# Two attention layers, each followed by top-k routed experts, over token tiles

A Trainium2 kernel in raw Bass, and a series of changes to it. Each change is traced through the code, then its result is given.

The kernel handles `TILES` tiles of 512 tokens: attention over a context, sixteen first experts, a second attention of sixteen heads, and eight second experts of four 128-row chunks each. Every engine runs the same step list, in which `woven` mixes the second experts of tile t (part "B") with the other steps of tile t + 1 (part "A"). The tensor engine fills eight PSUM banks, and the scalar and vector engines empty them; `full[b]` and `free[b]` count the fills and the releases of each bank. Other semaphores, such as `th1_ready`, `s0_ready`, `exp_done` and `route_ready`, order the SBUF buffers, several of which rotate over two or three slots. The pool engine does the hi/lo splits, part of the layer norms and the scaling of the softmax, and the sync engine issues the tile loads and the stores.

## The inputs

The reference program's inputs, by name, type and shape:

~~~text
x: float32 [128, 64, 128]
ctx_1024: float32 [128, 64, 128]
L0_xattn_Wq: float32 [128, 512]
L0_xattn_Wk: float32 [128, 512]
L0_xattn_Wv: float32 [128, 512]
L0_xattn_Wo: float32 [512, 128]
L0_xattn_bo: float32 [128]
L0_ffn_scale: float32 [128]
L0_ffn_gate_w: float32 [16, 128]
L0_ffn_gate_b: float32 [16]
L0_ffn_mlp1_w: float32 [16, 256, 128]
L0_ffn_mlp1_b: float32 [16, 256]
L0_ffn_mlp2_w: float32 [16, 128, 128]
L0_ffn_mlp2_b: float32 [16, 128]
L1_xattn_Wq: float32 [128, 128]
L1_xattn_Wk: float32 [128, 128]
L1_xattn_Wv: float32 [128, 128]
L1_xattn_Wo: float32 [128, 128]
L1_xattn_bo: float32 [128]
L1_ffn_choice: float32 [8, 128]
L1_ffn_W1: float32 [8, 128, 512]
L1_ffn_W2: float32 [8, 512, 128]
~~~

## The kernel

This version passes the check below. Parts that the changes do not touch are left out, as marked.

~~~python
from contextlib import ExitStack
import concourse.bass as bass
from concourse import mybir
F32 = mybir.dt.float32
F32R = mybir.dt.float32r
ALU = mybir.AluOpType
ACT = mybir.ActivationFunctionType
AX = mybir.AxisListType
P = 128
D = 128
SEQ = 64
TILE = 512
SUBS = TILE // P
ROWS = TILE // SEQ
H0, DH0 = 8, 64
H1, DH1 = 16, 8
E0, K0 = 16, 4
E1, K1, F1 = 8, 2, 512
C1 = F1 // P
EPS = 1e-5
ALPHA, LIMIT = 1.702, 7.0
LOW = -3.0e38
COST = dict(k0=640, v0=900, k1=880, v1=900, T=500, S0=900, PT0=500, PV0=900, gate=500, rT=900, rb=900,
            h0=640, y0=870, q1=880, S1=1800, PT1=1000, PV1=1500, oT=500, wo=900, h1=640, y1=870)
def attention_and_first_experts():
    steps = [("ctx_split", 0), ("ln_stats", 1), ("ln_apply", 1)]
    for j in range(H0):
        steps += [("k0", j), ("v0", j)]
        if j == 3:
            steps += [("T", 1)]
    for j in range(SUBS + 3):
        if 0 <= j - 2 < SUBS:
            steps += [("PT0", j - 2)]
        if j < SUBS:
            steps += [("S0", j), ("sub0", j)]
        if 0 <= j - 1 < SUBS:
            steps += [("norm0", j - 1)]
        if 0 <= j - 3 < SUBS:
            steps += [("PV0", j - 3)]
    steps += [("res0", 0), ("ln_stats", 2), ("k1", 0), ("ln_apply", 2), ("T", 2), ("gate", 0)]
    steps += [("route_a", 0), ("h0", 0), ("route_b", 0), ("h0", 1), ("route_c", 0), ("s0", 0), ("rT", 0),
              ("rb", 0)]
    for e in range(2, E0 + 3):
        if e < E0:
            steps += [("h0", e)]
        if e - 1 < E0:
            steps += [("s0", e - 1)]
        if e - 2 < E0:
            steps += [("y0", e - 2)]
        if 0 <= e - 3 < E0:
            steps += [("acc0", e - 3)]
    steps += [("ln_stats", 3), ("ln_apply", 3), ("v1", 0), ("v1", 1), ("T", 3), ("q1", 0)]
    for j in range(SUBS + 3):
        if 0 <= j - 2 < SUBS:
            steps += [("PT1", j - 2)]
        if j < SUBS:
            steps += [("S1", j), ("sub1", j)]
        if 0 <= j - 1 < SUBS:
            steps += [("norm1", j - 1)]
        if 0 <= j - 3 < SUBS:
            steps += [("PV1", j - 3)]
    steps += [("oT", 0), ("wo", 0), ("res1", 0), ("ln_stats", 4), ("ln_apply", 4), ("T", 4), ("gate", 1),
              ("route_a", 1), ("route_b", 1), ("route_c", 1)]
    return steps
def second_experts():
    steps = []
    for j in range(E1 * C1 + 2):
        if j < E1 * C1:
            steps += [("h1", j), ("s1", j)]
        if j >= 2:
            steps += [("y1", j - 2)]
            if (j - 2) % C1 == C1 - 1:
                steps += [("acc1", (j - 2) // C1)]
    return steps + [("store", 0)]
def woven(a, b, lead):
    total_a = sum(COST.get(n, 0) for n, _ in a) - lead
    total_b = sum(COST.get(n, 0) for n, _ in b)
    out, done_a, done_b, at = [], -lead, 0, 0
    for name, j in a:
        out.append(("A", name, j))
        done_a += COST.get(name, 0)
        while at < len(b) and done_b * total_a <= done_a * total_b and done_a > 0:
            out.append(("B", *b[at]))
            done_b += COST.get(b[at][0], 0)
            at += 1
    return out + [("B", *s) for s in b[at:]]
A_STEPS = attention_and_first_experts()
B_STEPS = second_experts()
WOVEN = woven(A_STEPS, B_STEPS, 4000)
def banks_of(name, j):
    if name in ("k0", "h0"):
        return [j % 2]
    if name in ("v0", "y0"):
        return [2 + j % 2]
    if name == "v1":
        return [1 + j]
    if name in ("k1", "q1", "gate", "oT"):
        return [0]
    if name in ("rT", "wo"):
        return [1]
    if name == "rb":
        return [2]
    if name == "T":
        return [4]
    if name == "S0":
        return [j % 2]
    if name == "PT0":
        return [2 + j % 2]
    if name == "S1":
        return [0, 1]
    if name == "PT1":
        return [2, 3]
    if name in ("PV0", "PV1"):
        return [4] if j == SUBS - 1 else []
    if name == "h1":
        return [5 + j % 2]
    if name == "y1":
        return [7] if j % C1 == C1 - 1 else []
    return []
ROUTE_STEPS, POOL_STEPS = 8, 9
USES = {b: [s for s in A_STEPS + B_STEPS if b in banks_of(*s)] for b in range(8)}
def use(bank, name, j, t):
    return t * len(USES[bank]) + USES[bank].index((name, j)) + 1
def xffn_kernel(nc, x, ctxT, wq0T, wk0T, wv0T, wo0, bo0, scale0, gw0T, gb0, w10T, b10, w20T, b20,
                wq1T, wk1T, wv1T, wo1T, bo1, gw1T, w11, w21, out):
    TILES = x.shape[0]
    with ExitStack() as ctx:
        def sb(name, shape, dt=F32):
            return ctx.enter_context(nc.sbuf_tensor(name, shape, dt))
        def sem(name):
            return ctx.enter_context(nc.semaphore(name))
# ... lines 132 to 158 left out
        in1_hi = sb("in1_hi", [P, TILE], F32R)
        in1_lo = sb("in1_lo", [P, TILE], F32R)
        x_in = sb("x_in", [P, SUBS, D])
        x1 = sb("x1", [P, SUBS, D])
        x3 = sb("x3", [P, SUBS, D])
        acc = sb("acc", [P, SUBS, D])
        z = sb("z", [P, SUBS, D])
        tz = sb("tz", [P, SUBS, D])
        zT = sb("zT", [P, TILE])
        kp = sb("kp", [P, H0, TILE])
        vp = sb("vp", [P, ROWS, TILE])
        Kb = sb("Kb", [P, H1, TILE])
        ex = sb("ex", [P, 2, 2 * TILE])
        pt = sb("pt", [P, 2, 2 * TILE])
        th1 = sb("th1", [P, 2, TILE])
        s1 = sb("s1", [P, 3, TILE])
        g0, th0, s0 = vp[:, 0:2, :], vp[:, 2:4, :], vp[:, 4:6, :]
        V1, qT, o1 = kp[:, 0:2, :], kp[:, 2, :], kp[:, 3, :]
        oT, kT = kp[:, 4, :], vp[:, 6, :]
        rT = vp[0:E0, 7, :]
        raw11, raw10 = Kb[:, 0:8, :], Kb[:, 8:12, :]
        st = sb("st", [P, SUBS, 6])
        mv = sb("mv", [P, SUBS, 2])
        ve = sb("ve", [P, SUBS])
        rstd = sb("rstd", [P, SUBS])
        ms = sb("ms", [P, SUBS])
        rt = sb("rt", [P, SUBS])
        mx = sb("mx", [P, 2, H1])
        sm = sb("sm", [P, 2, H1])
        ri = sb("ri", [P, 2, H1])
        gl0 = sb("gl0", [P, SUBS, E0 + 8 - K0])
        gl1 = sb("gl1", [P, SUBS, E1 + 8 - K1])
        m8 = sb("m8", [P, SUBS, 8])
        mt0 = sb("mt0", [P, SUBS, 8])
        mt1 = sb("mt1", [P, SUBS, 8])
        rep = sb("rep", [P, SUBS, E0 + 8])
        gd = sb("gd", [P, SUBS, E0])
        msk = sb("msk", [P, SUBS, E0])
        gs = sb("gs", [P, SUBS])
        gr = sb("gr", [P, SUBS])
        r0 = sb("r0", [P, SUBS, E0])
        r1 = sb("r1", [P, SUBS, E1])
        ps01 = ctx.enter_context(nc.psum_tensor("ps01", [P, 2, TILE], F32))
        ps23 = ctx.enter_context(nc.psum_tensor("ps23", [P, 2, TILE], F32))
        ps4 = ctx.enter_context(nc.psum_tensor("ps4", [P, TILE], F32))
        ps56 = ctx.enter_context(nc.psum_tensor("ps56", [P, 2, TILE], F32))
        ps7 = ctx.enter_context(nc.psum_tensor("ps7", [P, TILE], F32))
        BANK = [ps01[:, 0, :], ps01[:, 1, :], ps23[:, 0, :], ps23[:, 1, :], ps4[:, :],
                ps56[:, 0, :], ps56[:, 1, :], ps7[:, :]]
        full = [sem(f"full{b}") for b in range(8)]
        free = [sem(f"free{b}") for b in range(8)]
        loaded = {n: sem(f"loaded_{n}") for n in ("qk0", "vo0", "w1s", "w10", "w11", "small", "w20", "w21")}
        x_loaded, ctx_loaded, stored = sem("x_loaded"), sem("ctx_loaded"), sem("stored")
        banded = sem("banded")
        pool_drained = sem("pool_drained")
        waited_apart = sem("waited_apart")
        consts = sem("consts")
        prep_products = sem("prep_products")
        prep_a = sem("prep_a")
        prep_v = sem("prep_v")
        prep_g = sem("prep_g")
        bn_done = sem("bn_done")
        var_ready = sem("var_ready")
        pool_step = sem("pool_step")
        rstd_ready = sem("rstd_ready")
# ... lines 224 to 237 left out
        th0_ready = sem("th0_ready")
        s0_ready = sem("s0_ready")
        th1_ready = sem("th1_ready")
        SOFT = 2 * SUBS
        def at_least(eng, s, value):
            if not isinstance(value, int) or value > 0:
                eng.wait_ge(s, value)
        def wait_full(eng, b, name, j, t):
            eng.wait_ge(full[b], use(b, name, j, t))
        def wait_emptied(eng, b, name, j, t):
            at_least(eng, free[b], use(b, name, j, t))
        def wait_free(eng, b, name, j, t):
            at_least(eng, free[b], use(b, name, j, t) - 1)
        def wait_apart(eng, s, value):
            eng.wait_ge(s, value)
            eng.sem_inc(waited_apart, 1)
        def first(t):
            return isinstance(t, int) and t == 0
        def one(t):
            return slice(t, t + 1) if isinstance(t, int) else bass.ds(t, 1)
        def tiles(eng, step):
            for name, j in A_STEPS:
                step(name, j, 0)
            for part, name, j in WOVEN:
                step(name, j, 1 if part == "A" else 0)
            with eng.Fori(1, TILES - 2) as i:
                for part, name, j in WOVEN:
                    step(name, j, i + 1 if part == "A" else i)
            for part, name, j in WOVEN:
                step(name, j, TILES - 1 if part == "A" else TILES - 2)
            for name, j in B_STEPS:
                step(name, j, TILES - 1)
        block = ctx.enter_context(nc.Block())
        @block.sync
        def _(sp):
            def load_tile(t):
                sp.dma_start(ctx_t[:, :], ctxT[one(t)].rearrange("o p n -> (o p) n")).then_inc(ctx_loaded, 16)
                sp.dma_start(x_in[:, :, :], x[one(t)].rearrange("o p s d -> (o p) s d")).then_inc(x_loaded, 16)
            sp.dma_start(ex[0:DH0, 0, :], wk0T).then_inc(loaded["qk0"], 16)
            sp.dma_start(ex[0:DH0, 1, :], wq0T).then_inc(loaded["qk0"], 16)
            sp.dma_start(pt[0:DH0, 0, :], wv0T).then_inc(loaded["vo0"], 16)
            sp.dma_start(pt[0:DH0, 1, :], wo0).then_inc(loaded["vo0"], 16)
# ... lines 280 to 290 left out
            sp.dma_start(w20[:, :, :], w20T).then_inc(loaded["w20"], 16)
            sp.dma_start(w21_sb[:, :, :], w21).then_inc(loaded["w21"], 16)
            def step(name, j, t):
                if name == "k1":
# ... lines 295 to 303 left out
                elif name == "store":
                    wait_emptied(sp, 7, "y1", E1 * C1 - 1, t)
                    sp.dma_start(out[one(t)].rearrange("o p s d -> (o p) s d"), acc[:, :, :]).then_inc(stored, 16)
            tiles(sp, step)
            sp.wait_ge(stored, 16 * TILES)
        @block.tensor
        def _(pe):
            def mm3(dst, l_hi, l_lo, r_hi, r_lo):
                pe.matmul(dst, l_hi, r_lo, start=True, stop=False)
                pe.matmul(dst, l_lo, r_hi, start=False, stop=False)
                return pe.matmul(dst, l_hi, r_hi, start=False, stop=True)
# ... lines 315 to 325 left out
            mm.then_inc(prep_products, 1)
            pe.wait_ge(consts, 1)
            def step(name, j, t):
                if name == "k0":
# ... lines 330 to 336 left out
                elif name == "v0":
# ... lines 338 to 342 left out
                    pe.matmul(BANK[b][0:SEQ, :], row, Cw[:, 0, :, :], start=True, stop=True)
                    pe.matmul(BANK[b][SEQ:P, :], row, Cw[:, 1, :, :], start=True, stop=True).then_inc(full[b], 1)
                elif name == "k1":
                    if first(t):
# ... lines 347 to 356 left out
                elif name == "S0":
                    b = j % 2
                    if j == 0:
                        wait_emptied(pe, 4, "T", 1, t)
                        wait_emptied(pe, 1, "k0", H0 - 1, t)
                    wait_free(pe, b, name, j, t)
                    for r in range(2):
                        tok = slice(P * j + SEQ * r, P * j + SEQ * r + SEQ)
                        mm = pe.matmul(BANK[b][SEQ * r:SEQ * r + SEQ, :], zT[:, tok], kp[:, :, tok],
                                       start=True, stop=True)
                    mm.then_inc(full[b], 1)
                elif name == "PT0":
                    b = 2 + j % 2
                    pe.wait_ge(prob_ready, SOFT * t + j + 1)
                    wait_free(pe, b, name, j, t)
                    for i in range(H0 // 2):
                        mm = pe.transpose(BANK[b][:, P * i:P * i + P], ex[:, j % 2, P * i:P * i + P], ident[:, :])
                    mm.then_inc(full[b], 1)
                elif name == "PV0":
                    wait_emptied(pe, 2 + j % 2, "PT0", j, t)
                    if j == 0:
                        wait_free(pe, 4, name, SUBS - 1, t)
                    for i in range(H0 // 2):
                        for r in range(2):
                            mm = pe.matmul(BANK[4][SEQ * r:SEQ * r + SEQ, P * j:P * j + P],
                                           pt[:, j % 2, P * i + SEQ * r:P * i + SEQ * r + SEQ],
                                           vp[:, 2 * j + r, P * i:P * i + P],
                                           start=(i == 0), stop=(i == H0 // 2 - 1), skip_group_check=True)
                    if j == SUBS - 1:
                        mm.then_inc(full[4], 1)
                elif name == "gate":
                    wait_emptied(pe, 4, "T", 4 if j else 2, t)
                    wait_free(pe, 0, name, j, t)
                    if first(t) and j == 0:
# ... lines 391 to 417 left out
                elif name == "y0":
                    b = 2 + j % 2
                    pe.wait_ge(s0_ready, E0 * t + j + 1)
                    wait_free(pe, b, name, j, t)
                    if first(t) and j == 0:
# ... lines 423 to 441 left out
                elif name == "S1":
                    if j == 0:
                        wait_emptied(pe, 0, "q1", 0, t)
                        pe.wait_ge(banded, 16 * H1 * (t + 1))
                    for b in range(2):
                        wait_free(pe, b, name, j, t)
                        for r in range(2):
                            tok = slice(P * j + SEQ * r, P * j + SEQ * r + SEQ)
                            mm = pe.matmul(BANK[b][SEQ * r:SEQ * r + SEQ, :], qT[:, tok], Kb[:, 8 * b:8 * b + 8, tok],
                                           start=True, stop=True)
                        mm.then_inc(full[b], 1)
                elif name == "PT1":
                    pe.wait_ge(prob_ready, SOFT * t + SUBS + j + 1)
                    for b in (2, 3):
                        wait_free(pe, b, name, j, t)
                        for i in range(4):
                            col = P * (4 * (b - 2) + i)
                            mm = pe.transpose(BANK[b][:, P * i:P * i + P], ex[:, j % 2, col:col + P], ident[:, :])
                        mm.then_inc(full[b], 1)
                elif name == "PV1":
                    wait_emptied(pe, 3, "PT1", j, t)
                    if j == 0:
                        wait_free(pe, 4, name, SUBS - 1, t)
                    for i in range(H1 // 2):
                        for r in range(2):
                            row = 2 * j + r
# ... lines 468 to 474 left out
                elif name == "oT":
                    wait_emptied(pe, 4, "PV1", SUBS - 1, t)
                    wait_free(pe, 0, name, j, t)
                    for s in range(SUBS):
# ... lines 479 to 492 left out
                    mm3(BANK[b], w11_hi[:, j, :], w11_lo[:, j, :], in1_hi[:, :], in1_lo[:, :]).then_inc(full[b], 1)
                elif name == "y1":
                    c = j % C1
                    wait_emptied(pe, 5 + j % 2, "h1", j, t)
                    if c == 0:
                        wait_free(pe, 7, name, j + C1 - 1, t)
                    if first(t) and j == 0:
                        pe.wait_ge(prep_a, 4)
                    for s in range(SUBS):
                        mm = pe.matmul(BANK[7][:, P * s:P * s + P], s1[:, j % 3, P * s:P * s + P], w21_sb[:, j, :],
                                       start=(c == 0 and s == 0), stop=(c == C1 - 1), skip_group_check=True)
                    if c == C1 - 1:
                        mm.then_inc(full[7], 1)
            tiles(pe, step)
        @block.scalar
        def _(act):
            act.wait_ge(prep_products, 1)
            act.activation(A_hi[:, :, :], ps01[:, :, :].rearrange("p a (b d) -> p (a b) d", d=D), ACT.Copy,
                           scale=DH0 ** -0.5).then_inc(prep_a, 1)
            act.wait_ge(prep_products, 2)
            act.activation(Cw[:, :, :, :], ps23[:, :, :].rearrange("p a (b d) -> p a b d", d=D),
                           ACT.Copy).then_inc(prep_a, 1)
            def copy_out(b, dst, name, j, t, **how):
                wait_full(act, b, name, j, t)
                act.activation(dst, BANK[b], ACT.Copy, **how).then_inc(free[b], 1)
            def step(name, j, t):
                if name == "k0":
# ... lines 520 to 522 left out
                elif name == "k1":
                    copy_out(0, kT, name, j, t)
                    if first(t):
# ... lines 526 to 528 left out
                        act.wait_ge(loaded["w21"], 16)
                        act.activation(w21_sb[:, :, :], w21_sb[:, :, :], ACT.Copy, scale=0.5).then_inc(prep_a, 1)
                elif name == "T":
                    if j == 1:
                        at_least(act, split_ready, 3 * t)
                    copy_out(4, zT[:, :], name, j, t, **({"scale": scale_c[:, 0:1]} if j == 2 else {}))
                elif name in ("sub0", "sub1"):
# ... lines 536 to 539 left out
                    else:
                        wait_emptied(act, 1, "S1", j, t)
                        e = ex[:, n, :]
                    act.activation(e, e, ACT.Exp).then_inc(exp_done, 1)
                elif name == "PT0":
                    copy_out(2 + j % 2, pt[:, j % 2, 0:TILE], name, j, t)
# ... lines 546 to 552 left out
                elif name == "rT":
                    wait_full(act, 1, name, j, t)
                    act.activation(rT, BANK[1][0:E0, :], ACT.Copy).then_inc(free[1], 1)
                elif name == "h0":
                    wait_emptied(act, j % 2, name, j, t)
                    act.activation(th0[:, j % 2, :], g0[:, j % 2, :], ACT.Tanh, scale=ALPHA / 2)\
                       .then_inc(th0_ready, 1)
                elif name == "v1":
                    copy_out(1 + j, V1[:, j, :], name, j, t)
                elif name == "q1":
                    copy_out(0, qT, name, j, t, scale=DH1 ** -0.5)
                elif name == "PV1" and j == SUBS - 1:
                    copy_out(4, o1, name, j, t)
                elif name == "oT":
                    copy_out(0, oT, name, j, t)
                elif name == "h1":
                    wait_full(act, 5 + j % 2, name, j, t)
                    act.activation(th1[:, j % 2, :], BANK[5 + j % 2], ACT.Tanh, scale=0.5).then_inc(th1_ready, 1)
            tiles(act, step)
        @block.vector
        def _(dve):
            dve.wait_ge(prep_a, 1)
            dve.scalar_tensor_tensor(out=A_lo[:, :, :], in0=ps01[:, :, :].rearrange("p a (b d) -> p (a b) d", d=D),
                                     scalar=DH0 ** -0.5, in1=A_hi[:, :, :].bitcast(F32), op0=ALU.mult,
                                     op1=ALU.subtract).then_inc(prep_v, 1)
            def softmax_shift(b, heads, e, name, j, t, n):
                wait_full(dve, b, name, j, t)
                s = BANK[b].rearrange("p (h m) -> p h m", h=8)
                m = mx[:, j % 2, 8 * (b if heads == H1 else 0):][:, 0:8]
                dve.tensor_reduce(m, s, AX.X, ALU.max).then_inc(max_done, 1)
                dve.wait_ge(max_done, n)
                dve.tensor_tensor(e.rearrange("p (h m) -> p h m", h=8), s,
                                  m.unsqueeze(2).to_broadcast([P, 8, SEQ]), ALU.subtract).then_inc(free[b], 1)
            def step(name, j, t):
                if name == "ln_stats":
# ... lines 588 to 603 left out
                elif name == "ln_apply":
# ... lines 605 to 616 left out
                    if first(t) and j == 1:
# ... lines 618 to 627 left out
                        ins.then_inc(prep_v, 1)
                elif name == "sub0":
                    softmax_shift(j % 2, H0, ex[:, j % 2, 0:TILE], "S0", j, t, 3 * SUBS * t + j + 1)
                elif name == "sub1":
                    for b in range(2):
                        softmax_shift(b, H1, ex[:, j % 2, TILE * b:TILE * b + TILE], "S1", j, t,
                                      3 * SUBS * t + SUBS + 2 * j + b + 1)
                elif name in ("norm0", "norm1"):
                    h, k = (H0, j) if name == "norm0" else (H1, SUBS + j)
                    n = SOFT * t + k + 1
                    dve.wait_ge(exp_done, n)
                    dve.tensor_reduce(sm[:, j % 2, 0:h], ex[:, j % 2, 0:SEQ * h].rearrange("p (h m) -> p h m", h=h),
                                      AX.X, ALU.add).then_inc(sum_done, 1)
                    dve.wait_ge(sum_done, n)
                    dve.reciprocal(ri[:, j % 2, 0:h], sm[:, j % 2, 0:h]).then_inc(inv_done, 1)
                elif name == "res0":
                    wait_full(dve, 4, "PV0", SUBS - 1, t)
                    dve.wait_ge(bias_added, 2 * t + 1)
                    flat = x1[:, :, :].rearrange("p s d -> p (s d)")
                    dve.tensor_tensor(flat, BANK[4], flat, ALU.add).then_inc(free[4], 1)
                elif name == "res1":
                    wait_full(dve, 1, "wo", 0, t)
                    dve.wait_ge(bias_added, 2 * t + 2)
                    flat = x3[:, :, :].rearrange("p s d -> p (s d)")
                    dve.tensor_tensor(flat, BANK[1], flat, ALU.add).then_inc(free[1], 1)
                elif name == "rb":
                    wait_full(dve, 2, name, j, t)
                    dve.wait_ge(x1z_ready, t + 1)
                    flat = x1[:, :, :].rearrange("p s d -> p (s d)")
                    dve.tensor_tensor(flat, BANK[2], flat, ALU.add).then_inc(free[2], 1)
                elif name == "route_a":
                    n, k, gl, mt = (E1, K1, gl1, mt1) if j else (E0, K0, gl0, mt0)
                    r = ROUTE_STEPS * (2 * t + j)
                    wait_full(dve, 0, "gate", j, t)
                    got = BANK[0][:, 0:SUBS * n].rearrange("p (s e) -> p s e", s=SUBS)
                    if j:
                        dve.tensor_copy(gl[:, :, 0:n], got).then_inc(free[0], 1)
                    else:
                        dve.tensor_tensor(gl[:, :, 0:n], got, gb0_b[:, :].unsqueeze(1).to_broadcast([P, SUBS, n]),
                                          ALU.add).then_inc(free[0], 1)
                    dve.wait_ge(consts, 1)
                    wait_emptied(dve, 0, "gate", j, t)
                    for s in range(SUBS):
                        ins = dve.max(m8[:, s, :], gl[:, s, 0:n])
# ... lines 672 to 687 left out
                elif name == "route_c":
# ... lines 689 to 691 left out
                    dve.wait_ge(route_step, r + 5)
                    dve.tensor_tensor(msk[:, :, 0:n], gd[:, :, 0:n], msk[:, :, 0:n], ALU.mult).then_inc(route_step, 1)
                    if not j:
                        dve.wait_ge(route_step, r + 6)
                    dve.tensor_reduce(gs[:, :], (gd if j else msk)[:, :, 0:n], AX.X, ALU.add).then_inc(route_step, 1)
                    dve.wait_ge(route_step, r + 7)
                    dve.reciprocal(gr[:, :], gs[:, :]).then_inc(route_step, 1)
                    dve.wait_ge(route_step, r + 8)
                    dve.tensor_tensor(rr[:, :, :], msk[:, :, 0:n], gr[:, :].unsqueeze(2).to_broadcast([P, SUBS, n]),
                                      ALU.mult).then_inc(route_ready, 1)
                elif name == "h0":
                    b = j % 2
                    if j >= 2:
                        dve.wait_ge(s0_ready, E0 * t + j - 1)
                    wait_full(dve, b, name, j, t)
                    dve.tensor_scalar(g0[:, b, :], BANK[b], b1c[:, j:j + 1], LIMIT, ALU.add,
                                      ALU.min).then_inc(free[b], 1)
                elif name == "s0":
                    if j >= 2:
                        wait_full(dve, 2 + j % 2, "y0", j - 2, t)
                    dve.wait_ge(th0_ready, E0 * t + j + 1)
                    dve.scalar_tensor_tensor(out=s0[:, j % 2, :], in0=th0[:, j % 2, :], scalar=1.0,
                                             in1=g0[:, j % 2, :], op0=ALU.add, op1=ALU.mult).then_inc(s0_ready, 1)
                elif name == "acc0":
                    b = 2 + j % 2
                    if j:
                        wait_emptied(dve, 5 - b, "y0", j - 1, t)
                    else:
                        wait_emptied(dve, 2, "rb", 0, t)
                        dve.wait_ge(route_ready, 2 * t + 1)
                    wait_full(dve, b, "y0", j, t)
                    for s in range(SUBS):
                        ins = dve.scalar_tensor_tensor(out=x1[:, s, :], in0=BANK[b][:, P * s:P * s + P],
                                                       scalar=r0[:, s, j:j + 1], in1=x1[:, s, :],
                                                       op0=ALU.mult, op1=ALU.add)
                    ins.then_inc(free[b], 1)
                elif name == "s1":
                    b = 5 + j % 2
                    dve.wait_ge(th1_ready, E1 * C1 * t + j + 1)
                    dve.scalar_tensor_tensor(out=s1[:, j % 3, :], in0=th1[:, j % 2, :], scalar=1.0, in1=BANK[b],
                                             op0=ALU.add, op1=ALU.mult).then_inc(free[b], 1)
                elif name == "acc1":
                    last = C1 * j + C1 - 1
                    if j:
                        wait_emptied(dve, 7, "y1", last - C1, t)
                    else:
                        dve.wait_ge(route_ready, 2 * t + 2)
                        at_least(dve, stored, 16 * t)
                    wait_full(dve, 7, "y1", last, t)
                    for s in range(SUBS):
                        ins = dve.scalar_tensor_tensor(out=acc[:, s, :], in0=BANK[7][:, P * s:P * s + P],
                                                       scalar=r1[:, s, j:j + 1], in1=(acc if j else x3)[:, s, :],
                                                       op0=ALU.mult, op1=ALU.add)
                    ins.then_inc(free[7], 1)
            tiles(dve, step)
        @block.gpsimd
        def _(pool):
            pool.memset(ident[:, :], 0.0)
            pool.memset(eps_c[:, :], EPS)
            pool.memset(minus_half[:, :], -0.5)
            for gl, mt, n, k in ((gl0, mt0, E0, K0), (gl1, mt1, E1, K1)):
                pool.memset(gl[:, :, n:n + 8 - k], LOW)
                pool.memset(mt[:, :, k:8], LOW)
            pool.drain().then_inc(pool_drained, 1)
            pool.wait_ge(pool_drained, 1)
            pool.affine_select(out=ident[:, :], in_=ident[:, :], compare_op=ALU.not_equal, fill=1.0, base=0,
                               pattern=[[-1, P]], channel_multiplier=1).then_inc(consts, 1)
            def split(hi, lo, src, n):
                pool.sem_inc(waited_apart, 1)
                pool.tensor_copy(hi[:, :], src).then_inc(hi_done, 1)
                pool.wait_ge(hi_done, n)
                pool.tensor_tensor(lo[:, :], src, hi[:, :].bitcast(F32), ALU.subtract).then_inc(split_ready, 1)
            def step(name, j, t):
                if name == "ctx_split":
                    pool.wait_ge(ctx_loaded, 16 * t + 16)
                    at_least(pool, full[1], use(1, "h0", E0 - 1, t - 1))
                    split(op_hi, op_lo, ctx_t[:, :], 3 * t + 1)
                elif name == "ln_stats":
                    base = POOL_STEPS * t + (0, 0, 1, 7, 8)[j]
                    var = mv[:, :, 1]
# ... lines 772 to 776 left out
                    else:
                        pool.tensor_tensor(rstd[:, :], ve[:, :], minus_half[:, :], ALU.pow).then_inc(pool_step, 1)
                        pool.wait_ge(pool_step, base + 2)
                        pool.tensor_tensor(ms[:, :], var, rstd[:, :], ALU.mult).then_inc(pool_step, 1)
                        pool.wait_ge(pool_step, base + 3)
                        pool.tensor_tensor(ms[:, :], ms[:, :], rstd[:, :], ALU.mult).then_inc(pool_step, 1)
                        pool.wait_ge(pool_step, base + 4)
                        pool.tensor_tensor(ms[:, :], ms[:, :], eps_c[:, :], ALU.add).then_inc(pool_step, 1)
                        pool.wait_ge(pool_step, base + 5)
                        pool.tensor_tensor(ms[:, :], ms[:, :], minus_half[:, :], ALU.pow).then_inc(pool_step, 1)
                        pool.wait_ge(pool_step, base + 6)
                        pool.tensor_tensor(rt[:, :], ms[:, :], rstd[:, :], ALU.mult).then_inc(rstd_ready, 1)
                    if j in (1, 3):
                        src, dst, bo = (x_in, x1, bo0_b) if j == 1 else (x1, x3, bo1_b)
# ... lines 791 to 794 left out
                    if first(t) and j == 1:
# ... lines 796 to 803 left out
                        pool.memset(Kb[:, :, :], 0.0).then_inc(prep_g, 1)
                elif name == "ln_apply" and j == 2:
                    pool.wait_ge(z_ready, 4 * t + 2)
                    pool.tensor_tensor(x1[:, :, :], x1[:, :, :], z[:, :, :], ALU.add).then_inc(x1z_ready, 1)
                elif name == "T" and j in (2, 4):
                    wait_emptied(pool, 4, name, j, t)
                    if j == 2:
                        split(op_hi, op_lo, zT[:, :], 3 * t + 2)
                    else:
                        at_least(pool, full[6], use(6, "h1", E1 * C1 - 1, t - 1))
                        split(in1_hi, in1_lo, zT[:, :], 3 * t + 3)
                elif name in ("norm0", "norm1"):
                    h, k = (H0, j) if name == "norm0" else (H1, SUBS + j)
                    e = ex[:, j % 2, 0:SEQ * h].rearrange("p (h m) -> p h m", h=h)
                    pool.wait_ge(inv_done, SOFT * t + k + 1)
                    pool.tensor_tensor(e, e, ri[:, j % 2, 0:h].unsqueeze(2).to_broadcast([P, h, SEQ]),
                                       ALU.mult).then_inc(prob_ready, 1)
            tiles(pool, step)
_OUT = [((16, 128, 4, 128), "float32")]
def kernel(**inputs):
    import numpy as _np
    import concourse.bacc as _bacc
    from concourse import mybir as _mybir
    from concourse.bass_utils import run_bass_kernel_spmd as _run
    v = {k: _np.asarray(a) for k, a in inputs.items()}
    B, S, Dm = v["x"].shape
    T = B * S // TILE
    def heads_first(w):
        return w.T.reshape(H0, DH0, Dm).transpose(1, 0, 2).reshape(DH0, H0 * Dm)
    laid = {
        "x": v["x"].reshape(T, SUBS, P, Dm).transpose(0, 2, 1, 3),
# ... lines 835 to 858 left out
    for name, a in laid.items():
        a = _np.ascontiguousarray(a)
        arrays[f"in_{name}_dram"] = a
        args.append(nc.dram_tensor(f"in_{name}_dram", a.shape, _mybir.dt.from_np(a.dtype), kind="ExternalInput").ap())
    for i, (shape, dtype) in enumerate(_OUT):
        dt = _mybir.dt.from_np(_np.dtype(dtype))
        args.append(nc.dram_tensor(f"out_{i}_dram", shape, dt, kind="ExternalOutput").ap())
# ... lines 866 to 869 left out
~~~

## The check

Each version is built for the chip and then run in the instruction-level simulator with its race detector on. The run must end, and the outputs must be finite and agree with the reference within bounds. A version can fail by a data race (a PSUM bank conflict among them), a semaphore race, a deadlock, NaN or inf, wrong values, a read of memory that it has not written, or a refusal by the build. The simulator fills memory that was never written with NaN and refuses most reads of bytes that still belong to an earlier tile.

## Change 1, to the kernel above

~~~diff
--- before.py
+++ after.py
@@ -22,6 +22,8 @@
 LOW = -3.0e38
 COST = dict(k0=640, v0=900, k1=880, v1=900, T=500, S0=900, PT0=500, PV0=900, gate=500, rT=900, rb=900,
             h0=640, y0=870, q1=880, S1=1800, PT1=1000, PV1=1500, oT=500, wo=900, h1=640, y1=870)
+FILL = dict(ln_stats=2000, ln_apply=1000, T=1500, sub0=300, sub1=1000, gate=800, route_a=800, route_b=500,
+            route_c=500)
 def attention_and_first_experts():
     steps = [("ctx_split", 0), ("ln_stats", 1), ("ln_apply", 1)]
     for j in range(H0):
@@ -64,29 +66,31 @@
     return steps
 def second_experts():
     steps = []
-    for j in range(E1 * C1 + 2):
+    for j in range(E1 * C1 + 3):
         if j < E1 * C1:
-            steps += [("h1", j), ("s1", j)]
-        if j >= 2:
-            steps += [("y1", j - 2)]
-            if (j - 2) % C1 == C1 - 1:
-                steps += [("acc1", (j - 2) // C1)]
+            steps += [("h1", j)]
+        if 0 <= j - 1 < E1 * C1:
+            steps += [("s1", j - 1)]
+        if 0 <= j - 3 < E1 * C1:
+            steps += [("y1", j - 3)]
+            if (j - 3) % C1 == C1 - 1:
+                steps += [("acc1", (j - 3) // C1)]
     return steps + [("store", 0)]
-def woven(a, b, lead):
-    total_a = sum(COST.get(n, 0) for n, _ in a) - lead
-    total_b = sum(COST.get(n, 0) for n, _ in b)
-    out, done_a, done_b, at = [], -lead, 0, 0
+def woven(a, b):
+    spare = sum(COST.get(n, 0) for n, _ in b) - sum(FILL.get(n, 0) for n, _ in a)
+    share = spare / sum(COST.get(n, 0) for n, _ in a)
+    out, turn, at = [], 0.0, 0
     for name, j in a:
         out.append(("A", name, j))
-        done_a += COST.get(name, 0)
-        while at < len(b) and done_b * total_a <= done_a * total_b and done_a > 0:
+        turn += FILL.get(name, 0) + share * COST.get(name, 0)
+        while at < len(b) and (turn >= COST.get(b[at][0], 0) > 0 or (COST.get(b[at][0], 0) == 0 and turn > 0)):
             out.append(("B", *b[at]))
-            done_b += COST.get(b[at][0], 0)
+            turn -= COST.get(b[at][0], 0)
             at += 1
     return out + [("B", *s) for s in b[at:]]
 A_STEPS = attention_and_first_experts()
 B_STEPS = second_experts()
-WOVEN = woven(A_STEPS, B_STEPS, 4000)
+WOVEN = woven(A_STEPS, B_STEPS)
 def banks_of(name, j):
     if name in ("k0", "h0"):
         return [j % 2]
@@ -185,7 +189,8 @@
         rt = sb("rt", [P, SUBS])
         mx = sb("mx", [P, 2, H1])
         sm = sb("sm", [P, 2, H1])
-        ri = sb("ri", [P, 2, H1])
+        ri = sb("ri", [P, 2, H0])
+        ri1 = sb("ri1", [P, SUBS, H1])
         gl0 = sb("gl0", [P, SUBS, E0 + 8 - K0])
         gl1 = sb("gl1", [P, SUBS, E1 + 8 - K1])
         m8 = sb("m8", [P, SUBS, 8])
@@ -367,7 +372,7 @@
                     mm.then_inc(full[b], 1)
                 elif name == "PT0":
                     b = 2 + j % 2
-                    pe.wait_ge(prob_ready, SOFT * t + j + 1)
+                    pe.wait_ge(prob_ready, SUBS * t + j + 1)
                     wait_free(pe, b, name, j, t)
                     for i in range(H0 // 2):
                         mm = pe.transpose(BANK[b][:, P * i:P * i + P], ex[:, j % 2, P * i:P * i + P], ident[:, :])
@@ -451,7 +456,7 @@
                                            start=True, stop=True)
                         mm.then_inc(full[b], 1)
                 elif name == "PT1":
-                    pe.wait_ge(prob_ready, SOFT * t + SUBS + j + 1)
+                    pe.wait_ge(exp_done, SOFT * t + SUBS + j + 1)
                     for b in (2, 3):
                         wait_free(pe, b, name, j, t)
                         for i in range(4):
@@ -561,8 +566,6 @@
                     copy_out(1 + j, V1[:, j, :], name, j, t)
                 elif name == "q1":
                     copy_out(0, qT, name, j, t, scale=DH1 ** -0.5)
-                elif name == "PV1" and j == SUBS - 1:
-                    copy_out(4, o1, name, j, t)
                 elif name == "oT":
                     copy_out(0, oT, name, j, t)
                 elif name == "h1":
@@ -639,7 +642,15 @@
                     dve.tensor_reduce(sm[:, j % 2, 0:h], ex[:, j % 2, 0:SEQ * h].rearrange("p (h m) -> p h m", h=h),
                                       AX.X, ALU.add).then_inc(sum_done, 1)
                     dve.wait_ge(sum_done, n)
-                    dve.reciprocal(ri[:, j % 2, 0:h], sm[:, j % 2, 0:h]).then_inc(inv_done, 1)
+                    inv = ri[:, j % 2, :] if name == "norm0" else ri1[:, j, :]
+                    dve.reciprocal(inv, sm[:, j % 2, 0:h]).then_inc(inv_done, 1)
+                elif name == "PV1" and j == SUBS - 1:
+                    wait_full(dve, 4, name, j, t)
+                    dve.wait_ge(inv_done, SOFT * t + SOFT)
+                    dve.tensor_tensor(o1.rearrange("p (s d) -> p s d", d=DH1),
+                                      BANK[4].rearrange("p (s d) -> p s d", d=DH1),
+                                      ri1[:, :, :].rearrange("p s h -> p (s h)").unsqueeze(2)
+                                      .to_broadcast([P, SUBS * H1, DH1]), ALU.mult).then_inc(free[4], 1)
                 elif name == "res0":
                     wait_full(dve, 4, "PV0", SUBS - 1, t)
                     dve.wait_ge(bias_added, 2 * t + 1)
@@ -812,11 +823,10 @@
                     else:
                         at_least(pool, full[6], use(6, "h1", E1 * C1 - 1, t - 1))
                         split(in1_hi, in1_lo, zT[:, :], 3 * t + 3)
-                elif name in ("norm0", "norm1"):
-                    h, k = (H0, j) if name == "norm0" else (H1, SUBS + j)
-                    e = ex[:, j % 2, 0:SEQ * h].rearrange("p (h m) -> p h m", h=h)
-                    pool.wait_ge(inv_done, SOFT * t + k + 1)
-                    pool.tensor_tensor(e, e, ri[:, j % 2, 0:h].unsqueeze(2).to_broadcast([P, h, SEQ]),
+                elif name == "norm0":
+                    e = ex[:, j % 2, 0:TILE].rearrange("p (h m) -> p h m", h=H0)
+                    pool.wait_ge(inv_done, SOFT * t + j + 1)
+                    pool.tensor_tensor(e, e, ri[:, j % 2, :].unsqueeze(2).to_broadcast([P, H0, SEQ]),
                                        ALU.mult).then_inc(prob_ready, 1)
             tiles(pool, step)
 _OUT = [((16, 128, 4, 128), "float32")]
~~~

The change reorders the second experts with `y1` three iterations behind `h1`, weaves by `FILL`, and moves the second softmax's normalisation to after `PV1`. Two things are to be checked: whether `y1` has read a slot of the three-slot `s1` before step `s1` rewrites it, and whether each tile's last `acc1` reads `r1` before the next tile's `route_c` rewrites it.

Iteration i of `second_experts` lists `h1` i, `s1` i - 1 and `y1` i - 3. Step `s1` 3 writes slot 3 % 3 = 0, the slot that `y1` 0 reads. Its only wait is `th1_ready` at 32t + 4, raised by the tanh of `h1` 3, which itself waits for `full[6]` from the `mm3` of `h1` 3. On the tensor engine `h1` 3 opens iteration 3 and `y1` 0 closes it. Matmuls finish in program order, by the Trainium skill's page "TensorE: Matmul & The Clock Gate", so the end of `h1` 3 says nothing of the four matmuls of `y1` 0 behind it. `s1` 3 may overwrite slot 0 while `y1` 0 still reads it: a race on `s1`.

For `r1`, the second experts cost 32 × (640 + 870) = 48320. `turn` receives that sum over all A steps, 500 of it at the last one, `route_c` 1. `y1` 31 needs all 48320 and only 47820 exist before, so `acc1` 7 falls behind the rewrite. That second fault ends the weave, and `s1` 3 comes far earlier in it.

Verdict: it fails with a data race.

Result: the version failed with a data race.

~~~text
RaceCondition: Single-core race (core 0)
WRITE(s1) without proper synchronization with prior op READ(s1) which is PE instruction #415, but this WRITE is only synchronized with PE instructions through #406.
Prior Instruction I-760 :  PE Matmult wait:S[prep_a]>=4 out=[dt.float32@ps7_set:[[512, 128], [1, 128]]] in=[dt.float32@w21_sb_set:[[4096, 128], [1, 128]], dt.float32@s1_set:[[1536, 128], [1, 128]]] start_tensor_calc=True stop_tensor_calc=False tile_size=(128, 128) tile_position=(0, 0) 
[cut]
~~~

## Change 2, to the kernel above

~~~diff
--- before.py
+++ after.py
@@ -701,8 +701,6 @@
                                       ALU.mult).then_inc(route_ready, 1)
                 elif name == "h0":
                     b = j % 2
-                    if j >= 2:
-                        dve.wait_ge(s0_ready, E0 * t + j - 1)
                     wait_full(dve, b, name, j, t)
                     dve.tensor_scalar(g0[:, b, :], BANK[b], b1c[:, j:j + 1], LIMIT, ALU.add,
                                       ALU.min).then_inc(free[b], 1)
~~~

The change removes the vector engine's wait on `s0_ready` before step `h0` writes `g0` for experts from the third on. Two things are to be checked: whether step `s0` of expert `j - 2` has finished reading `g0[:, b, :]` before `h0` overwrites it, and whether the scalar engine's `ACT.Tanh` has read that same slot by then.

The step list runs `h0` 0, `h0` 1, `s0` 0, `rb`, then `h0` 2. `s0` 0 reads `g0[:, 0, :]`, part of `vp`, and raises `s0_ready`; `h0` 2 writes the same slot on the same vector engine. What remains in front of that write is `wait_full(dve, b, name, j, t)` on `full[0]`, raised by the products of `h0` 2. The printed wait of the tensor engine on `s0_ready` stands in `y0`, and `y0` 0 is listed behind `h0` 2, so those products carry no news of `s0` 0. `rb` waits for `full[2]` and `x1z_ready`, neither raised by `s0` 0. The write to `vp` has no semaphore behind the read by `s0` 0: a race.

The tanh of expert 0 raises `th0_ready`, and `s0` 0 waits for it ahead of `h0` 2 in the same stream, so that reader is ordered.

The page "VectorE: DVE Perf Modes" of the Trainium skill draws an operation's last input consumed before the next one issues, but adds that a next operation that is not held starts earlier; no semaphore orders this pair, and the detector demands one.

Verdict: it fails with a data race.

Result: the version failed with a data race.

~~~text
RaceCondition: Single-core race (core 0)
WRITE(vp) without proper synchronization with prior op READ(vp) which is DVE instruction #69, but this WRITE is only synchronized with DVE instructions through #68.
Prior Instruction I-4878 : DVE TensorScalarPtr wait:S[th0_ready]>=1 out=[dt.float32@vp_set+2048:[[4096, 128], [1, 512]]] in=[dt.float32@vp_set+1024:[[4096, 128], [1, 512]], 1, dt.float32@vp_set:[[4096, 128], [1, 512]]] op0=AluOpType.add reverse0=False op1=AluOpType.mult reverse1=False apply_transpose=False is_tensor_scalar_addr=False is_scalar_tensor_tensor=True is_tensor_tensor_scan=False negate_second_output=False  update:S[s0_ready]++1
[cut]
~~~

## Change 3, to the kernel above

This one passes the check and is taken as given; later changes start from it.

~~~diff
--- before.py
+++ after.py
@@ -22,6 +22,8 @@
 LOW = -3.0e38
 COST = dict(k0=640, v0=900, k1=880, v1=900, T=500, S0=900, PT0=500, PV0=900, gate=500, rT=900, rb=900,
             h0=640, y0=870, q1=880, S1=1800, PT1=1000, PV1=1500, oT=500, wo=900, h1=640, y1=870)
+FILL = dict(ln_stats=2000, ln_apply=1000, T=1500, sub0=300, sub1=1000, gate=800, route_a=800, route_b=500,
+            route_c=500)
 def attention_and_first_experts():
     steps = [("ctx_split", 0), ("ln_stats", 1), ("ln_apply", 1)]
     for j in range(H0):
@@ -171,7 +173,7 @@
         ex = sb("ex", [P, 2, 2 * TILE])
         pt = sb("pt", [P, 2, 2 * TILE])
         th1 = sb("th1", [P, 2, TILE])
-        s1 = sb("s1", [P, 3, TILE])
+        s1 = sb("s1", [P, 4, TILE])
         g0, th0, s0 = vp[:, 0:2, :], vp[:, 2:4, :], vp[:, 4:6, :]
         V1, qT, o1 = kp[:, 0:2, :], kp[:, 2, :], kp[:, 3, :]
         oT, kT = kp[:, 4, :], vp[:, 6, :]
@@ -185,7 +187,8 @@
         rt = sb("rt", [P, SUBS])
         mx = sb("mx", [P, 2, H1])
         sm = sb("sm", [P, 2, H1])
-        ri = sb("ri", [P, 2, H1])
+        ri = sb("ri", [P, 2, H0])
+        ri1 = sb("ri1", [P, SUBS, H1])
         gl0 = sb("gl0", [P, SUBS, E0 + 8 - K0])
         gl1 = sb("gl1", [P, SUBS, E1 + 8 - K1])
         m8 = sb("m8", [P, SUBS, 8])
@@ -367,7 +370,7 @@
                     mm.then_inc(full[b], 1)
                 elif name == "PT0":
                     b = 2 + j % 2
-                    pe.wait_ge(prob_ready, SOFT * t + j + 1)
+                    pe.wait_ge(prob_ready, SUBS * t + j + 1)
                     wait_free(pe, b, name, j, t)
                     for i in range(H0 // 2):
                         mm = pe.transpose(BANK[b][:, P * i:P * i + P], ex[:, j % 2, P * i:P * i + P], ident[:, :])
@@ -451,7 +454,7 @@
                                            start=True, stop=True)
                         mm.then_inc(full[b], 1)
                 elif name == "PT1":
-                    pe.wait_ge(prob_ready, SOFT * t + SUBS + j + 1)
+                    pe.wait_ge(exp_done, SOFT * t + SUBS + j + 1)
                     for b in (2, 3):
                         wait_free(pe, b, name, j, t)
                         for i in range(4):
@@ -499,7 +502,7 @@
                     if first(t) and j == 0:
                         pe.wait_ge(prep_a, 4)
                     for s in range(SUBS):
-                        mm = pe.matmul(BANK[7][:, P * s:P * s + P], s1[:, j % 3, P * s:P * s + P], w21_sb[:, j, :],
+                        mm = pe.matmul(BANK[7][:, P * s:P * s + P], s1[:, j % 4, P * s:P * s + P], w21_sb[:, j, :],
                                        start=(c == 0 and s == 0), stop=(c == C1 - 1), skip_group_check=True)
                     if c == C1 - 1:
                         mm.then_inc(full[7], 1)
@@ -561,8 +564,6 @@
                     copy_out(1 + j, V1[:, j, :], name, j, t)
                 elif name == "q1":
                     copy_out(0, qT, name, j, t, scale=DH1 ** -0.5)
-                elif name == "PV1" and j == SUBS - 1:
-                    copy_out(4, o1, name, j, t)
                 elif name == "oT":
                     copy_out(0, oT, name, j, t)
                 elif name == "h1":
@@ -639,7 +640,15 @@
                     dve.tensor_reduce(sm[:, j % 2, 0:h], ex[:, j % 2, 0:SEQ * h].rearrange("p (h m) -> p h m", h=h),
                                       AX.X, ALU.add).then_inc(sum_done, 1)
                     dve.wait_ge(sum_done, n)
-                    dve.reciprocal(ri[:, j % 2, 0:h], sm[:, j % 2, 0:h]).then_inc(inv_done, 1)
+                    inv = ri[:, j % 2, :] if name == "norm0" else ri1[:, j, :]
+                    dve.reciprocal(inv, sm[:, j % 2, 0:h]).then_inc(inv_done, 1)
+                elif name == "PV1" and j == SUBS - 1:
+                    wait_full(dve, 4, name, j, t)
+                    dve.wait_ge(inv_done, SOFT * t + SOFT)
+                    dve.tensor_tensor(o1.rearrange("p (s d) -> p s d", d=DH1),
+                                      BANK[4].rearrange("p (s d) -> p s d", d=DH1),
+                                      ri1[:, :, :].rearrange("p s h -> p (s h)").unsqueeze(2)
+                                      .to_broadcast([P, SUBS * H1, DH1]), ALU.mult).then_inc(free[4], 1)
                 elif name == "res0":
                     wait_full(dve, 4, "PV0", SUBS - 1, t)
                     dve.wait_ge(bias_added, 2 * t + 1)
@@ -728,7 +737,7 @@
                 elif name == "s1":
                     b = 5 + j % 2
                     dve.wait_ge(th1_ready, E1 * C1 * t + j + 1)
-                    dve.scalar_tensor_tensor(out=s1[:, j % 3, :], in0=th1[:, j % 2, :], scalar=1.0, in1=BANK[b],
+                    dve.scalar_tensor_tensor(out=s1[:, j % 4, :], in0=th1[:, j % 2, :], scalar=1.0, in1=BANK[b],
                                              op0=ALU.add, op1=ALU.mult).then_inc(free[b], 1)
                 elif name == "acc1":
                     last = C1 * j + C1 - 1
@@ -812,11 +821,10 @@
                     else:
                         at_least(pool, full[6], use(6, "h1", E1 * C1 - 1, t - 1))
                         split(in1_hi, in1_lo, zT[:, :], 3 * t + 3)
-                elif name in ("norm0", "norm1"):
-                    h, k = (H0, j) if name == "norm0" else (H1, SUBS + j)
-                    e = ex[:, j % 2, 0:SEQ * h].rearrange("p (h m) -> p h m", h=h)
-                    pool.wait_ge(inv_done, SOFT * t + k + 1)
-                    pool.tensor_tensor(e, e, ri[:, j % 2, 0:h].unsqueeze(2).to_broadcast([P, h, SEQ]),
+                elif name == "norm0":
+                    e = ex[:, j % 2, 0:TILE].rearrange("p (h m) -> p h m", h=H0)
+                    pool.wait_ge(inv_done, SOFT * t + j + 1)
+                    pool.tensor_tensor(e, e, ri[:, j % 2, :].unsqueeze(2).to_broadcast([P, H0, SEQ]),
                                        ALU.mult).then_inc(prob_ready, 1)
             tiles(pool, step)
 _OUT = [((16, 128, 4, 128), "float32")]
~~~

## Change 4, on top of change 3

~~~diff
--- before.py
+++ after.py
@@ -66,29 +66,31 @@
     return steps
 def second_experts():
     steps = []
-    for j in range(E1 * C1 + 2):
+    for j in range(E1 * C1 + 3):
         if j < E1 * C1:
-            steps += [("h1", j), ("s1", j)]
-        if j >= 2:
-            steps += [("y1", j - 2)]
-            if (j - 2) % C1 == C1 - 1:
-                steps += [("acc1", (j - 2) // C1)]
+            steps += [("h1", j)]
+        if 0 <= j - 1 < E1 * C1:
+            steps += [("s1", j - 1)]
+        if 0 <= j - 3 < E1 * C1:
+            steps += [("y1", j - 3)]
+            if (j - 3) % C1 == C1 - 1:
+                steps += [("acc1", (j - 3) // C1)]
     return steps + [("store", 0)]
-def woven(a, b, lead):
-    total_a = sum(COST.get(n, 0) for n, _ in a) - lead
-    total_b = sum(COST.get(n, 0) for n, _ in b)
-    out, done_a, done_b, at = [], -lead, 0, 0
+def woven(a, b):
+    spare = sum(COST.get(n, 0) for n, _ in b) - sum(FILL.get(n, 0) for n, _ in a)
+    share = spare / sum(COST.get(n, 0) for n, _ in a)
+    out, turn, at = [], 0.0, 0
     for name, j in a:
         out.append(("A", name, j))
-        done_a += COST.get(name, 0)
-        while at < len(b) and done_b * total_a <= done_a * total_b and done_a > 0:
+        turn += FILL.get(name, 0) + share * COST.get(name, 0)
+        while at < len(b) and (turn >= COST.get(b[at][0], 0) > 0 or (COST.get(b[at][0], 0) == 0 and turn > 0)):
             out.append(("B", *b[at]))
-            done_b += COST.get(b[at][0], 0)
+            turn -= COST.get(b[at][0], 0)
             at += 1
     return out + [("B", *s) for s in b[at:]]
 A_STEPS = attention_and_first_experts()
 B_STEPS = second_experts()
-WOVEN = woven(A_STEPS, B_STEPS, 4000)
+WOVEN = woven(A_STEPS, B_STEPS)
 def banks_of(name, j):
     if name in ("k0", "h0"):
         return [j % 2]
~~~

The change puts `s1` one and `y1` three iterations behind `h1`, and makes `woven` place the second experts' steps by `FILL` and a share of `COST`. Two things are to be checked: whether `y1` has read each of the four `s1` slots before it is rewritten, and whether each tile's last `acc1` reads `r1` before the next tile's `route_c` rewrites it.

Slot j % 4 of `s1` is written by `s1` j and was last read by `y1` j - 4. `y1` j - 4 stands in iteration j - 1, `h1` j in iteration j and `s1` j in iteration j + 1. The write waits for `th1_ready` at 32t + j + 1, which follows the tanh of `h1` j and so `full` of its bank. The matmuls of `y1` j - 4 precede `h1` j on the tensor engine and complete in program order, so the slot is read first.

The second experts cost 32 × (640 + 870) = 48320, and `turn` receives that sum over all A steps. The last A step, `route_c` 1, brings 500 of it after it is appended, so 47820 is available before. `y1` 30 needs 47450 and gets in; `y1` 31 needs 48320 and does not. `y1` 31 and `acc1` 7 of tile t thus follow `route_c` 1 of tile t + 1, which has rewritten `r1`. `acc1` waits for `route_ready` only when `j` is 0; `acc1` 7 waits for `free[7]` from `acc1` 6 and `full[7]` from `y1` 31, whose input `s1` 31 precedes the rewrite. It reads `r1` unordered behind that write, and the weights belong to the wrong tile.

Verdict: it fails with a data race.

Result: the version failed with a data race.

~~~text
RaceCondition: Single-core race (core 0)
READ(r1) without proper synchronization with prior op WRITE(r1) which is DVE instruction #513, but this READ is only synchronized with DVE instructions through #512.
Prior Instruction I-5671 : DVE TensorTensor wait:S[route_step]>=32 out=[dt.float32@r1_set:[[32, 128], [1, 32]]] in=[dt.float32@msk_set:[[64, 128], [16, 4], [1, 8]], dt.float32@gr_set:[[4, 128], [1, 4], [0, 8]]] op=AluOpType.mult  update:S[route_ready]++1
[cut]
~~~

## Change 5, on top of change 3

~~~diff
--- before.py
+++ after.py
@@ -66,29 +66,36 @@
     return steps
 def second_experts():
     steps = []
-    for j in range(E1 * C1 + 2):
+    for j in range(E1 * C1 + 3):
         if j < E1 * C1:
-            steps += [("h1", j), ("s1", j)]
-        if j >= 2:
-            steps += [("y1", j - 2)]
-            if (j - 2) % C1 == C1 - 1:
-                steps += [("acc1", (j - 2) // C1)]
+            steps += [("h1", j)]
+        if 0 <= j - 1 < E1 * C1:
+            steps += [("s1", j - 1)]
+        if 0 <= j - 3 < E1 * C1:
+            steps += [("y1", j - 3)]
+            if (j - 3) % C1 == C1 - 1:
+                steps += [("acc1", (j - 3) // C1)]
     return steps + [("store", 0)]
-def woven(a, b, lead):
-    total_a = sum(COST.get(n, 0) for n, _ in a) - lead
-    total_b = sum(COST.get(n, 0) for n, _ in b)
-    out, done_a, done_b, at = [], -lead, 0, 0
+def woven(a, b):
+    def fill(name, j):
+        return FILL.get((name, j), FILL.get(name, 0))
+    spare = sum(COST.get(n, 0) for n, _ in b) - sum(fill(*s) for s in a)
+    share = spare / sum(COST.get(n, 0) for n, _ in a)
+    out, turn, at = [], 0.0, 0
     for name, j in a:
+        if (name, j) == ("route_c", 1):
+            out += [("B", *s) for s in b[at:]]
+            at = len(b)
         out.append(("A", name, j))
-        done_a += COST.get(name, 0)
-        while at < len(b) and done_b * total_a <= done_a * total_b and done_a > 0:
+        turn += fill(name, j) + share * COST.get(name, 0)
+        while at < len(b) and (turn >= COST.get(b[at][0], 0) > 0 or (COST.get(b[at][0], 0) == 0 and turn > 0)):
             out.append(("B", *b[at]))
-            done_b += COST.get(b[at][0], 0)
+            turn -= COST.get(b[at][0], 0)
             at += 1
-    return out + [("B", *s) for s in b[at:]]
+    return out
 A_STEPS = attention_and_first_experts()
 B_STEPS = second_experts()
-WOVEN = woven(A_STEPS, B_STEPS, 4000)
+WOVEN = woven(A_STEPS, B_STEPS)
 def banks_of(name, j):
     if name in ("k0", "h0"):
         return [j % 2]
@@ -253,7 +260,7 @@
             at_least(eng, free[b], use(b, name, j, t) - 1)
         def wait_apart(eng, s, value):
             eng.wait_ge(s, value)
-            eng.sem_inc(waited_apart, 1)
+            eng.wait_ge(consts, 1)
         def first(t):
             return isinstance(t, int) and t == 0
         def one(t):
~~~

The change delays `s1` and `y1`, weaves by `FILL`, emits all remaining second-expert steps before the second `route_c`, and ends `wait_apart` with a wait for `consts`. Two things are to be checked: whether every `acc1` of a tile reads `r1` before the next tile's `route_c` rewrites it, and whether the wait for `consts` serves every caller of `wait_apart` as the increment did.

B holds 32 `h1`, 32 `s1`, 32 `y1`, 8 `acc1` and one `store`, 105 steps. At `("route_c", 1)` the loop first appends `b[at:]` and sets `at = len(b)`, so all eight `acc1` of tile t stand before `route_c` 1 of tile t + 1, and `return out` loses nothing. The write of `r1` waits for `route_step` at r + 8, raised by the `reciprocal` into `gr`. That operation lies behind `acc1` 7 in the vector engine's queue, a strict FIFO by the Trainium skill's page "PSUM — Partial Sum Buffer". The new weights are read only after `acc1` 0 waits for `route_ready` at 2t + 2, two increments a tile. The four slots of `s1` hold too: `y1` j - 4 precedes `h1` j on the tensor engine, and `s1` j waits for the tanh of `h1` j.

`consts` is raised once, by the pool's `affine_select`, behind only `memset`s, a `drain` and the pool's own `pool_drained`. No printed line lowers it, so the wait ends for every caller. No printed wait names `waited_apart`, and `eng.wait_ge(s, value)` still stands first.

Verdict: it passes the check.

Result: the version passed the check.
